# A change to a kernel

A Trainium2 kernel in raw Bass. Each change is traced through the code before it is run; then its result is given, and at the end why.

## The inputs

From the reference program:

~~~python
kernel_name = 'mk_sandwich_d2_jaxref_r8_55eb37'
~~~

The reference program's inputs, by name, type and shape:

~~~text
L0_attn_x: float32 [2, 1024, 256]
L0_attn_wq: float32 [256, 256]
L0_attn_wk: float32 [256, 64]
L0_attn_wv: float32 [256, 64]
L0_attn_wo: float32 [256, 256]
L0_ffn_W_fc: float32 [1024, 256]
L0_ffn_W_proj: float32 [256, 1024]
L1_attn_W_in: float32 [256, 1216]
L1_attn_W_out: float32 [512, 256]
L1_attn_dt_bias: float32 [64]
L1_attn_A_log: float32 [64]
L1_attn_D_param: float32 [64]
L1_attn_B_bias: float32 [64, 64]
L1_attn_C_bias: float32 [64, 64]
L1_attn_rope_freqs: float32 [64, 32]
L1_attn_norm_w: float32 [512]
L1_ffn_factors: float32 [8, 256, 256]
L1_ffn_bias: float32 [256]
~~~

## The kernel

This version passes the check below. Parts that the changes do not touch are left out, as marked.

~~~python
from contextlib import ExitStack
import numpy as np
import concourse.bass as bass
# ... lines 4 to 10 stand in the diff
P = 128
BLOCKS = 4
ARENA = 43392
C = 256
KC = C // P
EPS_LN = 1e-5
H0, G0, D0, WIN = 16, 4, 16, 32
# ... lines 18 to 21 left out
MAX_BANKS = (0, 1, 5)
EPS_FF = float(np.finfo(np.float32).eps)
HID, GROUP = 1024, 64
HK = HID // P
HEADS, HD, NS = 64, 8, 64
DI = HEADS * HD
ROT = NS // 2
EPS_SS = 1e-6
Q = 64
# ... lines 31 to 36 stand in the diff
        if n <= 4:
# ... lines 38 to 42 left out
    for i in range(-2, NT + 1):
# ... lines 44 to 64 left out
                plan.append(units[at_u]); at_u += 1
# ... lines 66 to 71 stand in the diff
    def take(self, *shape, dt=F32, parts=P):
        n = int(np.prod(shape))
        words = n if dt == F32 else (n + 1) // 2
        flat = self.region[0:parts, self.used:self.used + words]
        self.used += words
        if dt != F32:
            flat = flat.bitcast(dt)
        assert self.used <= self.region.shape[1], self.used
        if len(shape) == 1:
            return flat
        names = "abcdef"[:len(shape)]
        return flat.rearrange(f"p ({' '.join(names)}) -> p {' '.join(names)}", **dict(zip(names, shape)))
def build(nc, x, wq, wk, wv, wo, w_fc, w_proj, w_in, w_out, dt_bias, a_log, d_param, b_bias, c_bias, freqs, norm_w,
          factors, bias, ident_d, cos_d, sin_d, masks_d, reset_d, pick_d, spread_d, steps_d, heads_d, out):
    NB, T, _ = x.shape
    NT = T // P
    plan = attention_plan(NT)
    npieces = sum(s[0] == "max" for s in plan)
    nunits = sum(s[0] == "score" for s in plan)
    ctx = ExitStack()
    with ctx:
        def sb(name, shape, dt=F32):
            return ctx.enter_context(nc.sbuf_tensor(name, shape, dt))
        def sem(name):
            return ctx.enter_context(nc.semaphore(name))
        PS = ctx.enter_context(nc.psum_tensor("PS", [P, 8, 512], F32))
        def psb(bank, n=1):
            return PS[:, bank, :].bitcast(BF16)
        ident = sb("ident", [P, P])
# ... lines 101 to 111 left out
        fsum = sb("fsum", [P, KC, C])
        bias_s = sb("bias_s", [P, C])
        dtb = sb("dtb", [P, HEADS])
        dpar = sb("dpar", [P, HEADS])
        rate = sb("rate", [P, 1])
        pick = sb("pick", [P, 2, 64])
        spread = sb("spread", [P, PAIRS + P])
        rows = sb("rows", [P, 4, PAIRS])
        X = sb("X", [P, NT, C])
        S = sb("S", [P, NT, C])
        XN = S
        XT = sb("XT", [P, KC, T])
# ... lines 124 to 133 stand in the diff
        region = sb("region", [P, ARENA])
        sbl = sb
        arena = Arena(region)
        def sb(name, shape, dt=F32):
            return arena.take(*shape[1:], dt=dt, parts=shape[0])
# ... lines 139 to 168 left out
        arena = Arena(region)
# ... lines 170 to 173 left out
        w1T = arena.take(KC, HID)
        w2T = arena.take(HK, C)
        fac = arena.take(KC, RANK, C)
        w1T_d = nc.dram_tensor("w1T_scratch", (P, KC * HID), F32, kind="Internal").ap()
        w2T_d = nc.dram_tensor("w2T_scratch", (P, HK * C), F32, kind="Internal").ap()
        onesc = sbl("onesc", [P, 1])
        touch = sbl("touch", [P, 1])
        gs = sbl("gs", [P, NT])
        arena = Arena(region)
        arena.used = spare_at
        FE = arena.take(3, 8, P, dt=BF16, parts=PAIRS)
        ones_b = arena.take(T, dt=BF16)
        steps_f = arena.take(T)[0:112]
        heads_f = arena.take(4 * P)
        assert arena.used <= attention_used
        arena.used = attention_used
        XF = arena.take(NT, C)
        arena.used = attention_used
        TW = arena.take(2, 2048)
# ... lines 193 to 200 left out
        arena = Arena(region)
# ... lines 202 to 208 left out
        BCD = arena.take(NT, 3 * NS)
# ... lines 210 to 226 left out
        arena.used = shared
# ... lines 228 to 239 left out
        arena.used = max(arena.used, setup_used, prep_used)
# ... lines 241 to 245 left out
        steps = arena.take(T, dt=BF16)
# ... lines 247 to 254 stand in the diff
        masks_f = arena.take(2 * P + H0 * WIN)
        bb = arena.take(2, 2, NS, parts=PAIRS)
        fr = arena.take(2, ROT, parts=PAIRS)
        ex = arena.take(4, 2, 2, ROT, parts=PAIRS)
        FR = arena.take(2, ROT, parts=PAIRS)
        FP = arena.take(3, 2, ROT, dt=BF16, parts=PAIRS)
        alog = arena.take(1)
        assert arena.used <= small_at + PAIRS * P // 2, arena.used - small_at
        arena.used = shared
# ... lines 264 to 271 left out
# ... lines 272 to 277 stand in the diff
# ... lines 278 to 283 left out
        s_qxt = sem("qx_transposed")
        s_qt = sem("qt_ready")
        s_sm = sem("max_scores_ready")
        s_smu = sem("max_scores_used")
# ... lines 288 to 291 left out
        s_ol = sem("local_out_ready")
# ... lines 293 to 295 left out
        s_mr = sem("max_rows_placed")
        s_st = sem("scores_ready")
        s_p = sem("probs_ready")
        s_pv = sem("probs_used")
        s_og = sem("out_copied")
# ... lines 301 to 306 left out
        s_s = sem("block_out_ready")
        s_res = sem("residual_done")
        s_out = sem("stored")
# ... lines 310 to 316 stand in the diff
        s_wtp = sem("ternary_transposed")
        s_wtc = sem("ternary_copied")
        s_wts = sem("ternary_stored")
        s_w1 = sem("ff_weights_loaded")
# ... lines 321 to 325 left out
        s_hs = sem("hidden_squares_summed")
        s_qs = sem("mean_squares_ready")
# ... lines 328 to 330 left out
        s_in = sem("in_proj_ready")
        s_inc = sem("in_proj_copied")
# ... lines 333 to 356 left out
        s_fz = sem("turn_weights_loaded")
        s_fzz = sem("turn_weights_zeroed")
        s_kw = sem("loop_constants_loaded")
        s_kc = sem("loop_constants_ready")
# ... lines 361 to 365 left out
        s_nz = sem("negative_turn_weights_ready")
# ... lines 367 to 384 left out
        s_yd = sem("pair_out_added")
# ... lines 386 to 391 left out
# ... lines 392 to 398 stand in the diff
        NCONST = 2
# ... lines 400 to 405 stand in the diff
            xv = lambda b: x[b:b + 1].rearrange("o (t p) c -> p (o t) c", p=P)
            sp.dma_start(X[:], xv(0)).then_inc(s_x, 16)
# ... lines 408 to 430 left out
            def loop_constants():
# ... lines 432 to 439 left out
                for k in range(4):
                    for q in range(3):
                        r = 32 * q + 8 * k
                        sp.dma_start(FZ[r:r + 8].rearrange("r (i k) c -> r k i c", k=4)[:, k], rates[k, q]).then_inc(s_fz, 16)
                sp.dma_start(parts_d[:, 3, :], ones_b).then_inc(s_fz, 16)
            for b in range(NB):
                for i in range(NT):
                    sp.wait_ge(s_ms, b * NT + i + 1)
# ... lines 448 to 463 stand in the diff
                sp.dma_start(parts_d[:, 0:3, :], LP).then_inc(s_lps, 16)
                sp.wait_ge(s_lps, (b + 1) * 16)
                sp.wait_ge(s_fz, 13 * 16)
# ... lines 467 to 494 left out
# ... lines 495 to 507 stand in the diff
                pool.wait_ge(s_w, 16 * NLOAD)
                nc.gpsimd.memset(FZ, 0.0)
                nc.gpsimd.memset(FE, 0.0)
                pool.drain()
# ... lines 512 to 519 stand in the diff
# ... lines 520 to 541 left out
            def ternary_weights():
# ... lines 543 to 588 left out
                for z in (UI, US, DEC):
# ... lines 590 to 599 stand in the diff
                    nc.gpsimd.memset(vt[:, :, :, D0 + 1:], 0.0)
                    pool.drain()
# ... lines 602 to 611 stand in the diff
                    pool.wait_ge(s_qxt, b * NT + max(i - 1, 0))
                    nc.gpsimd.tensor_tensor(touch[:], onesc[:], onesc[:], ALU.mult)
# ... lines 614 to 617 left out
                    ):
                        src = part[:, r, H0:20, :].unsqueeze(2)
                        last = nc.gpsimd.tensor_copy(dst, src)
                    qx = QX[:, r, 0:H0]
                    for dst, part in ((qx[:, :, 3:4, :], SP2), (qx[:, :, 4:5, :], SP2), (qx[:, :, 5:6, :], SP3)):
                        nc.gpsimd.tensor_copy(dst, part[:, r, 0:H0, :].unsqueeze(2))
                    pool.drain().then_inc(s_qx, 1)
# ... lines 625 to 636 stand in the diff
                nc.gpsimd.tensor_tensor(LS[64:128], LS[64:128], LQ[64:128, 0], ALU.subtract)
# ... lines 638 to 641 left out
                def slots(it):
                    for k in range(4):
                        n, r = it * 4 + k, k % 2
                        pool.wait_ge(s_pm, at(b, n))
                        nc.gpsimd.tensor_tensor(PB1[:, r], PB1[:, r], PB2, ALU.add).then_inc(s_bb, 1)
                slots(0)
# ... lines 648 to 653 stand in the diff
                for i in range(lo, hi):
                    act.wait_ge(s_xtp, b * BLOCKS * NT + block * NT + i + 1)
                    nc.scalar.copy(XT[:, :, i * P:(i + 1) * P],
                                   PS[:, 6 + i % 2, 0:KC * P].rearrange("p (k t) -> p k t", k=KC)).then_inc(s_xt, 1)
            act.wait_ge(s_first, 16 * NFIRST)
# ... lines 659 to 683 stand in the diff
# ... lines 684 to 712 left out
                for step in plan:
                    kind, i = step[:2]
                    if kind == "score":
# ... lines 716 to 721 stand in the diff
                        nc.scalar.activation(PLE[:], PL[:], ACT.Exp).then_inc(s_ple, 1)
                    elif kind == "local3":
                        act.wait_ge(s_ol, b * NT + i + 1)
# ... lines 725 to 734 left out
                    elif kind == "out2":
                        act.wait_ge(s_att, b * NT + i + 1)
                        nc.scalar.mul(ATT[:], PS[:, 6, 0:KC * P].rearrange("p (k t) -> p k t", k=KC), 0.5).then_inc(s_atc, 1)
                    elif kind == "out3":
# ... lines 739 to 747 stand in the diff
# ... lines 748 to 751 left out
                        if k > 0:
                            act.wait_ge(s_hh, b * 16 + u)
# ... lines 754 to 761 stand in the diff
                        nc.scalar.copy(YF[:, c], PS[:, 5 + c, :]).then_inc(s_yfc, 1)
                    act.wait_ge(s_wts, 32 * half)
                    for j in range(2):
# ... lines 765 to 776 stand in the diff
# ... lines 777 to 859 left out
                for i in range(NT + 2):
# ... lines 861 to 872 left out
                    if i > 1:
                        n = i - 2
                        act.wait_ge(s_so, b * NT + n + 1)
                        nc.scalar.copy(S[:, n, :], PS[:, 4 + n % 2, 0:C]).then_inc(s_s, 1)
# ... lines 877 to 883 stand in the diff
                    nc.vector.bn_stats(bst[:, i, :], src[:, i, :])
                dve.drain()
# ... lines 886 to 926 stand in the diff
                for i in range(lo, hi):
# ... lines 928 to 940 stand in the diff
# ... lines 941 to 945 left out
                    bc = lambda t, a, e: t[:, i, a:e].unsqueeze(1).to_broadcast([P, 20, e - a])
# ... lines 947 to 961 left out
                for step in plan:
# ... lines 963 to 996 left out
                    elif kind == "out1":
# ... lines 998 to 1007 left out
                        for n, (o, a) in enumerate(((og, AG), (ol, AL))):
                            nc.vector.tensor_tensor(a[:].rearrange("p (g h d) -> p g h d", g=G0, h=HPG), o[:, :, :, 0:D0],
                                             RG[:, n, :].rearrange("p (g h) -> p g h",
                                                                   g=G0).unsqueeze(3).to_broadcast([P, G0, HPG, D0]), ALU.mult)
                        dve.drain()
# ... lines 1013 to 1021 stand in the diff
                        nc.vector.tensor_reduce(fsum[:], fac.rearrange("p k r e -> p k e r"), AX, ALU.add).then_inc(s_fs, 1)
# ... lines 1023 to 1035 stand in the diff
                nc.vector.tensor_tensor(BSQ, BCD[:, :, 0:2 * NS], BCD[:, :, 0:2 * NS], ALU.mult)
# ... lines 1037 to 1039 left out
                nc.vector.tensor_scalar(var[:, 0:2 * NT], var[:, 0:2 * NT], 1.0 / NS, EPS_SS, ALU.mult, ALU.add)
# ... lines 1041 to 1048 stand in the diff
                dve.drain()
# ... lines 1050 to 1125 left out
                    slots(it, False, False)
# ... lines 1127 to 1156 stand in the diff
            mm = nc.tensor.matmul
# ... lines 1158 to 1195 stand in the diff
                        pe.wait_ge(s_qk, b * NT + max(i - 1, 0))
# ... lines 1197 to 1230 left out
                for step in plan:
# ... lines 1232 to 1276 left out
                    elif kind == "score":
# ... lines 1278 to 1282 left out
                        pe.wait_ge(s_p, b * nunits + max(u - 1, 0))
                        o = PS[:, 2 + u % 2, :]
                        last = mm(o, KT[:, g, j * P:(j + 1) * P], QT[:, g * HPG:(g + 1) * HPG, i * P:(i + 1) * P],
                                  start=True, stop=j != i)
# ... lines 1287 to 1292 stand in the diff
                    elif kind == "out1":
                        pe.wait_ge(s_og, b * NT + i + 1)
# ... lines 1295 to 1309 left out
                    elif kind == "out3":
                        pe.wait_ge(s_atc, b * NT + i + 1)
# ... lines 1312 to 1325 stand in the diff
                        u = half * HK + k
                        pe.wait_ge(s_rl, b * 16 + max(u - 3, 0))
                        for c in range(KC):
# ... lines 1329 to 1336 stand in the diff
                        for k in range(HK):
                            last = mm(PS[:, 5 + c, :], w2T[:, k, c * P:(c + 1) * P],
                                      hT[:, k, half * 512:(half + 1) * 512], start=k == 0, stop=k == HK - 1)
                        last.then_inc(s_yf, 1)
                    pe.wait_ge(s_hs, b * 2 + half + 1)
                    for i in range(half * 4, half * 4 + 4):
                        last = mm(PS[:, 4, i:i + 1], HQ[:, 0, (i % 4) * P:(i % 4 + 1) * P], onesc[:], start=True, stop=True)
                    last.then_inc(s_qs, 1)
                    pe.wait_ge(s_yfc, b * 4 + half * 2 + 2)
                    for j in range(2):
                        for i in range(2):
                            for c in range(KC):
# ... lines 1349 to 1356 stand in the diff
                                  start=c == 0, stop=c == KC - 1)
                    last.then_inc(s_in, 1)
                def project_x(i):
                    if i == 2:
                        pe.wait_ge(s_inc, (b + 1) * NT)
                    if i > 3:
                        pe.wait_ge(s_xc, b * NT + i - 3)
                    for c in range(KC):
# ... lines 1365 to 1372 stand in the diff
                    last = tr(PS[:, 4 + i // 4, (i % 4) * P:(i % 4 + 1) * P],
# ... lines 1374 to 1486 left out
                def slots(it, first, last_):
                    for k in range(4):
# ... lines 1489 to 1501 left out
                        elif not last_:
# ... lines 1503 to 1509 stand in the diff
                pe.wait_ge(s_mv0, (b + 1) * 4 * 16)
                for k in range(3):
                    if k:
                        pe.wait_ge(s_t1, b * PAIRS + k)
# ... lines 1514 to 1522 left out
                for i in range(NT + 2):
# ... lines 1524 to 1536 left out
                    if i > 1:
                        n = i - 2
                        pe.wait_ge(s_gtc, b * NT + n + 1)
                        pe.wait_ge(s_s, b * BLOCKS * NT + 2 * NT + max(n - 1, 0))
# ... lines 1541 to 1551 stand in the diff
# ... lines 1552 to 1563 left out
        ident=np.eye(P, dtype=np.float32), cos=by_tile(cos), sin=by_tile(sin), masks=masks,
# ... lines 1565 to 1569 left out
        steps=np.concatenate([
            np.where(r[0:64, None] > np.arange(T)[None, :] % Q, NEG, 0.0),
            np.where(r[0:48, None] % 16 == np.arange(T)[None, :] // Q, -1.0, 0.0),
        ], axis=0).astype(np.float32),
        heads=np.stack([(r[:, None] >= 96) & ((r[:, None] - 96) // 8 == k) & (r[:, None] % 4 < 3)
                        & (r[:, None] % 8 // 4 == r[None, :] // 64) for k in range(4)], axis=1
                       ).reshape(P, 4 * P).astype(np.float32))
# ... lines 1577 to 1597 left out
~~~

## The check

Each version is built for the chip and then run in the instruction-level simulator with its race detector on. The run must end, and the outputs must be finite and agree with the reference within bounds. A version can fail by a data race, a semaphore race, a deadlock, NaN or inf, wrong values, a read of memory that it has not written, or a refusal by the build. The simulator fills memory that was never written with NaN and refuses most reads of bytes that still belong to an earlier tile.

## Change 1, to the kernel above

~~~diff
--- before.py
+++ after.py
@@ -4,7 +4,6 @@
 from concourse import mybir
 F32 = mybir.dt.float32
 BF16 = mybir.dt.bfloat16
-I32 = mybir.dt.int32
 ALU = mybir.AluOpType
 ACT = mybir.ActivationFunctionType
 AX = mybir.AxisListType.X
@@ -31,6 +30,8 @@
 PAIRS = HEADS // 2
 ROUND = 1.5 * 2.0 ** 23
 RANK = 8
+ROOTS = ("att", "att_a", "ff_a", "att_b", "ff_b", "ffq_0", "ffo_0", "ss_0", "ffq_1", "ffo_1", "ss_1", "bc",
+         "gq_0", "go_0", "rk_0", "gq_1", "go_1", "rk_1", "out_0", "out_1")
 def attention_plan(NT):
     def pieces(i):
         n = i + 1
@@ -66,6 +67,10 @@
         if i + 2 < NT:
             plan.append(("split", i + 2))
     return plan
+def late_slot(step):
+    _, _, j, g = step
+    q = j * G0 + g
+    return q // 3 if q % 3 == 2 and q < 27 else None
 class Arena:
     def __init__(self, region):
         self.region, self.used = region, 0
@@ -124,10 +129,8 @@
         bst = sb("bst", [P, NT, 6])
         mv = sb("mv", [P, NT, 2])
         var = sb("var", [P, 2 * NT])
-        rs0 = sb("rs0", [P, 2 * NT])
-        nwt = sb("nwt", [P, 2, 2 * NT])
+        power = sb("power", [P, 2 * NT])
         rstd = sb("rstd", [P, 2 * NT])
-        seed = sb("seed", [P, 2 * NT], I32)
         coef = sb("coef", [P, NT])
         mcoef = sb("mcoef", [P, 4, NT])
         carried = sb("carried", [P, NT])
@@ -247,8 +250,8 @@
         FZ = arena.take(PAIRS, P, dt=BF16)
         small_at = arena.used
         NFZ = arena.take(PAIRS, P, dt=BF16)
-        whole = arena.take(2, P, dt=BF16, parts=1)
-        ones_r = arena.take(512, dt=BF16, parts=1)
+        whole = arena.take(2, P, dt=BF16, parts=96)
+        ones_r = arena.take(512, dt=BF16, parts=96)
         heads = arena.take(4, P, dt=BF16)
         loop_used = arena.used
         arena.used = small_at
@@ -272,6 +275,8 @@
         s_wb = sem("bf16_identity_ready")
         s_one = sem("constants_set")
         s_x = sem("x_loaded")
+        s_va = sem("variance_ready")
+        s_rt = sem("root_ready")
         s_xn = sem("xn_ready")
         s_xtp = sem("xn_transposed")
         s_xt = sem("xt_ready")
@@ -310,7 +315,6 @@
         s_ex = sem("row_params_expanded")
         s_zero = sem("zero_backgrounds")
         s_sq = sem("gated_squares_ready")
-        s_rp = sem("row_params_ready")
         s_na = sem("decay_rates_ready")
         s_fs = sem("factor_sum_ready")
         s_wq = sem("ternary_ready")
@@ -392,7 +396,8 @@
         s_f = sem("rank_out_ready")
         s_first = sem("attention_inputs_loaded")
         s_fac = sem("factors_loaded")
-        s_xf = sem("x_moved")
+        s_xr = sem("x_loaded_again")
+        s_w2 = sem("second_ff_weights_loaded")
         block = ctx.enter_context(nc.Block())
         NLOAD = 13
         NFIRST = 7
@@ -400,6 +405,8 @@
         LAST = PAIRS // 4 - 1
         def at(b, n, back=0):
             return b * PAIRS + (max(n - back, -1) + 1 if isinstance(n, int) else n - back + 1)
+        def rooted(b, name):
+            return b * len(ROOTS) + ROOTS.index(name) + 1
         @block.sync
         def _(sp):
             row = lambda v, n: v.rearrange("(o n) -> o n", o=1).to_broadcast([P, n])
@@ -448,16 +455,20 @@
                     for j in range(3):
                         sp.dma_start(QT[SPLIT + j:SPLIT + j + 1, :, i * P:(i + 1) * P],
                                      MS[j * H0:(j + 1) * H0, :]).then_inc(s_mr, 16)
+                    if b > 0 and i == 1:
+                        sp.wait_ge(s_qxt, (b + 1) * NT)
+                        sp.wait_ge(s_wts, 32)
+                        sp.dma_start(w1T.rearrange("p k h -> p (k h)"), w1T_d).then_inc(s_w1, 16)
+                if b > 0:
+                    sp.wait_ge(s_mr, (b + 1) * NT * 48)
+                    sp.wait_ge(s_ol, (b + 1) * NT)
+                    sp.dma_start(w2T.rearrange("p k c -> p (k c)"), w2T_d).then_inc(s_w2, 16)
                 if b == 0:
                     loop_constants()
-                sp.wait_ge(s_s, b * BLOCKS * NT + NT)
                 if b == 0:
+                    sp.wait_ge(s_s, NT)
                     sp.dma_start(fac[:, 0], factors[:, 0:P, :].rearrange("r p e -> p r e")).then_inc(s_fac, 16)
                     sp.dma_start(fac[:, 1], factors[:, P:, :].rearrange("r p e -> p r e")).then_inc(s_fac, 16)
-                else:
-                    sp.wait_ge(s_wts, 32)
-                    sp.dma_start(w1T.rearrange("p k h -> p (k h)"), w1T_d).then_inc(s_w1, 16)
-                    sp.dma_start(w2T.rearrange("p k c -> p (k c)"), w2T_d).then_inc(s_w1, 16)
                 sp.wait_ge(s_s, b * BLOCKS * NT + 2 * NT)
                 sp.dma_start(RST, reset_d).then_inc(s_rst, 16)
                 sp.wait_ge(s_lp, b + 1)
@@ -495,13 +506,19 @@
                 if b + 1 < NB:
                     sp.wait_ge(s_gg, b * NT + 1)
                     sp.dma_start(XF, xv(b + 1)).then_inc(s_x, 16)
-                sp.wait_ge(s_res, b + 1)
-                sp.dma_start(out[b:b + 1].rearrange("o (t p) c -> p (o t) c", p=P), X[:]).then_inc(s_out, 16)
-            sp.wait_ge(s_out, 16 * NB)
+                result = out[b:b + 1].rearrange("o (t p) c -> p (o t) c", p=P)
+                for g in range(2):
+                    sp.wait_ge(s_res, 2 * b + g + 1)
+                    sp.dma_start(result[:, 4 * g:4 * g + 4], X[:, 4 * g:4 * g + 4]).then_inc(s_out, 16)
+                if b + 1 < NB:
+                    sp.wait_ge(s_out, 32 * (b + 1))
+                    sp.dma_start(X[:], xv(b + 1)).then_inc(s_xr, 16)
+            sp.wait_ge(s_out, 32 * NB)
         @block.gpsimd
         def _(pool):
             nc.gpsimd.memset(rate[0:64], 1.0)
             nc.gpsimd.memset(onesc[:], 1.0)
+            nc.gpsimd.memset(power[:], -0.5)
             pool.drain().then_inc(s_zero, 1)
             def loop_constants():
                 pool.wait_ge(s_qxt, NT)
@@ -512,8 +529,10 @@
                 for j in range(2):
                     nc.gpsimd.memset(FE[:, 0, 4 * j + 3, 64 * j:64 * j + ROT], 0.25)
                 nc.gpsimd.memset(ones_b, 1.0)
-                nc.gpsimd.memset(whole[:, 0], ROUND)
-                nc.gpsimd.memset(whole[:, 1], -ROUND)
+                nc.gpsimd.memset(whole, 0.0)
+                pool.drain()
+                nc.gpsimd.memset(whole[0:1, 0], ROUND)
+                nc.gpsimd.memset(whole[0:1, 1], -ROUND)
                 nc.gpsimd.memset(ones_r, 1.0)
                 pool.drain().then_inc(s_fzz, 1)
                 for w in range(2):
@@ -590,10 +609,10 @@
                     nc.gpsimd.memset(z, 0.0)
                     pool.drain()
                 pool.drain().then_inc(s_zero, 1)
-            for b in range(NB):
-                pool.wait_ge(s_out, b * 16)
-                nc.gpsimd.tensor_tensor(touch[:], onesc[:], onesc[:], ALU.mult)
-                pool.drain()
+            def root(b, name, dst, lo=0, hi=NT):
+                pool.wait_ge(s_va, rooted(b, name))
+                nc.gpsimd.tensor_tensor(dst[:, lo:hi], var[:, lo:hi], power[:, lo:hi], ALU.pow).then_inc(s_rt, 1)
+            def attention_constants():
                 nc.gpsimd.memset(KT[SPLIT:SPLIT + 3, :, :], 1.0)
                 pool.drain()
                 for vt in (V, VW):
@@ -602,10 +621,9 @@
                     nc.gpsimd.memset(vt[:, :, :, D0:D0 + 1], 1.0)
                     pool.drain()
                 pool.drain().then_inc(s_one, 1)
-                if b > 0:
-                    pool.wait_ge(s_x, (b + 1) * 16)
-                    nc.gpsimd.tensor_tensor(X[:], XF, onesc[:].unsqueeze(2).to_broadcast([P, NT, C]), ALU.mult)
-                    pool.drain().then_inc(s_xf, 1)
+            attention_constants()
+            for b in range(NB):
+                root(b, "att", rstd)
                 for i in range(NT):
                     r = i % 2
                     pool.wait_ge(s_spl, b * NT + i + 1)
@@ -625,12 +643,22 @@
                 if b == 0:
                     loop_constants()
                     ternary_weights()
+                root(b, "att_a", coef, 0, NT - 2)
+                root(b, "ff_a", rstd, 0, NT - 2)
+                root(b, "att_b", coef, NT - 2, NT)
+                root(b, "ff_b", rstd, NT - 2, NT)
                 for half in range(2):
                     for k in range(1, HK):
                         pool.wait_ge(s_hq, b * 16 + half * HK + k + 1)
                         nc.gpsimd.tensor_tensor(HQ[:, 0], HQ[:, 0], HQ[:, k], ALU.add)
                         pool.drain()
                     pool.drain().then_inc(s_hs, 1)
+                for half in range(2):
+                    g = slice(4 * half, 4 * half + 4)
+                    root(b, f"ffq_{half}", rstd, g.start, g.stop)
+                    root(b, f"ffo_{half}", coef, g.start, g.stop)
+                    root(b, f"ss_{half}", rstd, g.start, g.stop)
+                root(b, "bc", rstd, 0, 2 * NT)
                 pool.wait_ge(s_lp, b + 1)
                 nc.gpsimd.tensor_tensor(LQ[64:128, 0], LS[64:128], onesc[64:128].to_broadcast([HEADS, T]), ALU.mult)
                 pool.drain()
@@ -648,6 +676,12 @@
                 with pool.Fori(1, LAST) as it:
                     slots(it)
                 slots(LAST)
+                if b + 1 < NB:
+                    pool.wait_ge(s_yd, (b + 1) * PAIRS)
+                    attention_constants()
+                for name, dst, g in (("gq_0", rstd, 0), ("go_0", coef, 0), ("rk_0", rstd, 0), ("gq_1", rstd, 1),
+                                     ("go_1", coef, 1), ("rk_1", rstd, 1), ("out_0", coef, 0), ("out_1", coef, 1)):
+                    root(b, name, dst, 4 * g, 4 * g + 4)
         @block.scalar
         def _(act):
             def transposed_input(b, block, lo=0, hi=NT):
@@ -659,25 +693,25 @@
             nc.scalar.copy(identb[:], ident[:])
             nc.scalar.copy(masks[:], masks_f)
             nc.scalar.mul(nident[:], ident[:], -1.0).then_inc(s_wb, 1)
-            def late_constants():
-                act.wait_ge(s_wtp, 1)
-                nc.scalar.copy(rows[:], PS[:, 4, 0:4 * PAIRS].rearrange("p (k r) -> p k r", k=4)).then_inc(s_rp, 1)
-                act.wait_ge(s_kw, 16 * NCONST)
-                act.wait_ge(s_zero, 2)
-                nc.scalar.copy(steps[0:112], steps_f)
-                nc.scalar.copy(heads, heads_f.rearrange("p (k c) -> p k c", k=4)).then_inc(s_kc, 1)
-                act.drain()
-                act.wait_ge(s_fz, 13 * 16)
-                dst = [w1T.rearrange("p k h -> p (k h)"), w2T.rearrange("p k c -> p (k c)")]
-                for u in range(8):
-                    act.wait_ge(s_wtp, u + 1)
-                    nc.scalar.copy(dst[u // 4][:, (u % 4) * 512:(u % 4 + 1) * 512], PS[:, u % 4, :]).then_inc(s_wtc, 1)
-                act.wait_ge(s_wtc, 8)
-                act.dma_start(w1T_d, dst[0]).then_inc(s_wts, 16)
-                act.dma_start(w2T_d, dst[1]).then_inc(s_wts, 16)
-                nc.scalar.activation(rate[64:128], alog[64:128], ACT.Exp)
-                act.drain()
-                nc.scalar.mul(rate[64:128], rate[64:128], -1.0).then_inc(s_na, 1)
+            weights = [w1T.rearrange("p k h -> p (k h)"), w2T.rearrange("p k c -> p (k c)")]
+            def late_constants(n):
+                act.wait_ge(s_wtp, n + 1)
+                src = PS[:, MAX_BANKS[n % 3], :]
+                if n == 0:
+                    nc.scalar.copy(rows[:], src[:, 0:4 * PAIRS].rearrange("p (k r) -> p k r", k=4)).then_inc(s_wtc, 1)
+                    act.wait_ge(s_kw, 16 * NCONST)
+                    act.wait_ge(s_zero, 2)
+                    nc.scalar.copy(steps[0:112], steps_f)
+                    nc.scalar.copy(heads, heads_f.rearrange("p (k c) -> p k c", k=4)).then_inc(s_kc, 1)
+                    act.drain()
+                    act.wait_ge(s_fz, 13 * 16)
+                else:
+                    u = n - 1
+                    nc.scalar.copy(weights[u // 4][:, (u % 4) * 512:(u % 4 + 1) * 512], src).then_inc(s_wtc, 1)
+                if n == 8:
+                    act.wait_ge(s_wtc, 9)
+                    act.dma_start(w1T_d, weights[0]).then_inc(s_wts, 16)
+                    act.dma_start(w2T_d, weights[1]).then_inc(s_wts, 16)
             for b in range(NB):
                 transposed_input(b, 0)
                 act.wait_ge(s_one, b + 1)
@@ -716,6 +750,8 @@
                         act.wait_ge(s_st, b * nunits + u + 1)
                         act.wait_ge(s_pv, b * nunits + max(u - 2 * G0 + 1, 0))
                         nc.scalar.activation(PB[:, u % (2 * G0), :], PS[:, 2 + u % 2, :], ACT.Exp).then_inc(s_p, 1)
+                        if b == 0 and i == NT - 1 and late_slot(step) is not None:
+                            late_constants(late_slot(step))
                         u += 1
                     elif kind == "local2":
                         act.wait_ge(s_slu, b * NT + i + 1)
@@ -739,9 +775,10 @@
                         act.wait_ge(s_wo, b * NT + i + 1)
                         nc.scalar.copy(S[:, i, :], PS[:, 7, 0:C]).then_inc(s_s, 1)
                 if b == 0:
-                    late_constants()
-                transposed_input(b, 1, 0, NT // 2)
-                s0 = b * BLOCKS * NT + NT
+                    nc.scalar.activation(rate[64:128], alog[64:128], ACT.Exp)
+                    act.drain()
+                    nc.scalar.mul(rate[64:128], rate[64:128], -1.0).then_inc(s_na, 1)
+                transposed_input(b, 1, 0, 4)
                 for half in range(2):
                     for k in range(HK + 1):
                         u = half * HK + k
@@ -754,8 +791,11 @@
                             act.wait_ge(s_qs, b * 2 + half)
                             nc.scalar.activation(HQ[:, k - 1], hT[:, k - 1, half * 512:(half + 1) * 512],
                                                  ACT.Square).then_inc(s_hq, 1)
-                    if half == 0:
-                        transposed_input(b, 1, NT // 2, NT)
+                        if half == 0 and k in (5, 7):
+                            transposed_input(b, 1, k - 1, k + 1)
+                    if b == 0 and half == 1:
+                        act.wait_ge(s_fz, 13 * 16)
+                        nc.scalar.mul(NFZ[0:96], FZ[0:96], -1.0).then_inc(s_nz, 1)
                     for c in range(KC):
                         act.wait_ge(s_yf, b * 4 + half * 2 + c + 1)
                         act.wait_ge(s_y, b * 4 + half * 2)
@@ -765,12 +805,11 @@
                         act.wait_ge(s_y, b * 4 + half * 2 + j + 1)
                         i = half * 4 + 2 * j
                         nc.scalar.copy(S[:, i:i + 2, :].rearrange("p t c -> p (t c)"), PS[:, (7, 5)[j], :]).then_inc(s_s, 2)
-                transposed_input(b, 2)
-                act.wait_ge(s_fz, 13 * 16)
-                nc.scalar.mul(NFZ[0:96], FZ[0:96], -1.0).then_inc(s_nz, 1)
-                for i in range(NT):
-                    act.wait_ge(s_in, b * NT + i + 1)
-                    nc.scalar.copy(BCD[:, i, :], PS[:, 2 + i % 2, 0:3 * NS]).then_inc(s_inc, 1)
+                for g in range(2):
+                    transposed_input(b, 2, 4 * g, 4 * g + 4)
+                    for i in range(4 * g, 4 * g + 4):
+                        act.wait_ge(s_in, b * NT + i + 1)
+                        nc.scalar.copy(BCD[:, i, :], PS[:, 2 + i % 2, 0:3 * NS]).then_inc(s_inc, 1)
                 def copy_x(i):
                     act.wait_ge(s_ix, b * NT + i + 1)
                     nc.scalar.copy(XS[:, i, :], PS[:, i % 4, :]).then_inc(s_xc, 1)
@@ -877,7 +916,7 @@
                 transposed_input(b, 3)
         @block.vector
         def _(dve):
-            def moments(src, arrived=None, lo=0, hi=NT):
+            def moments(src, lo=0, hi=NT, arrived=None):
                 for i in range(lo, hi):
                     if arrived is not None:
                         dve.wait_ge(s_s, arrived + i + 1)
@@ -886,41 +925,27 @@
                 for i in range(lo, hi):
                     nc.vector.bn_aggr(mv[:, i, :], bst[:, i, :])
                 dve.drain()
-            def root(dst, lo=0, hi=NT):
+            def root():
+                dve.drain().then_inc(s_va, 1)
+            def variance(lo=0, hi=NT):
+                nc.vector.tensor_scalar(var[:, lo:hi], mv[:, lo:hi, 1], EPS_LN, None, ALU.add)
+                root()
+            def scaled_variance(lo, hi):
                 w = slice(lo, hi)
-                nc.vector.tensor_scalar(seed[:, w], var[:, w].bitcast(I32), 1, None, ALU.logical_shift_right)
-                nc.vector.tensor_scalar(nwt[:, 1, w], var[:, w], -0.5, None, ALU.mult)
+                nc.vector.tensor_tensor(var[:, w], rstd[:, w], rstd[:, w], ALU.mult)
                 dve.drain()
-                nc.vector.tensor_scalar(rs0[:, w].bitcast(I32), seed[:, w], -1, 0x5F3759DF, ALU.mult, ALU.add)
+                nc.vector.tensor_tensor(var[:, w], var[:, w], mv[:, w, 1], ALU.mult)
                 dve.drain()
-                for step in range(3):
-                    nc.vector.tensor_tensor(nwt[:, 0, w], rs0[:, w], rs0[:, w], ALU.mult)
-                    dve.drain()
-                    nc.vector.tensor_tensor(nwt[:, 0, w], nwt[:, 0, w], nwt[:, 1, w], ALU.mult)
-                    dve.drain()
-                    nc.vector.scalar_tensor_tensor(dst[:, w] if step == 2 else rs0[:, w], nwt[:, 0, w], 1.5,
-                                                   rs0[:, w], ALU.add, ALU.mult)
-                    dve.drain()
-            def norm_input(X=X, lo=0, hi=NT):
-                moments(X, None, lo, hi)
-                nc.vector.tensor_scalar(var[:, lo:hi], mv[:, lo:hi, 1], EPS_LN, None, ALU.add)
-                dve.drain()
-                root(rstd, lo, hi)
+                nc.vector.tensor_scalar(var[:, w], var[:, w], EPS_LN, None, ALU.add)
+                root()
+            def normalized(b, name, X=X, lo=0, hi=NT):
+                dve.wait_ge(s_rt, rooted(b, name))
                 for i in range(lo, hi):
                     nc.vector.tensor_scalar(XN[:, i, :], X[:, i, :], mv[:, i, 0:1], rstd[:, i:i + 1], ALU.subtract,
                                             ALU.mult).then_inc(s_xn, 1)
-            def norm_output(block, rms=False, lo=0, hi=NT):
+            def added(b, name, block, lo, hi, rms=False):
                 w = slice(lo, hi)
-                if rms:
-                    nc.vector.tensor_tensor(var[:, w], rstd[:, w], rstd[:, w], ALU.mult)
-                    dve.drain()
-                    nc.vector.tensor_tensor(var[:, w], var[:, w], mv[:, w, 1], ALU.mult)
-                    dve.drain()
-                    nc.vector.tensor_scalar(var[:, w], var[:, w], EPS_LN, None, ALU.add)
-                else:
-                    nc.vector.tensor_scalar(var[:, w], mv[:, w, 1], EPS_LN, None, ALU.add)
-                dve.drain()
-                root(coef, lo, hi)
+                dve.wait_ge(s_rt, rooted(b, name))
                 if rms:
                     nc.vector.tensor_tensor(coef[:, w], coef[:, w], rstd[:, w], ALU.mult)
                     dve.drain()
@@ -928,13 +953,18 @@
                     nc.vector.scalar_tensor_tensor(X[:, i, :], S[:, i, :], coef[:, i:i + 1], X[:, i, :], ALU.mult, ALU.add)
                 nc.vector.tensor_tensor(mcoef[:, block, w], mv[:, w, 0], coef[:, w], ALU.mult)
                 dve.drain()
-            def first_norms(b, lo, hi):
-                moments(S, b * BLOCKS * NT, lo, hi)
-                norm_output(0, False, lo, hi)
-                norm_input(X, lo, hi)
+            def attention_norms(b, lo, hi, g):
+                moments(S, lo, hi, b * BLOCKS * NT)
+                variance(lo, hi)
+                added(b, f"att_{g}", 0, lo, hi)
+                moments(X, lo, hi)
+                variance(lo, hi)
+                normalized(b, f"ff_{g}", X, lo, hi)
             for b in range(NB):
                 dve.wait_ge(s_x, (b + 1) * 16)
-                norm_input(XF if b else X)
+                moments(XF if b else X)
+                variance()
+                normalized(b, "att", XF if b else X)
                 dve.wait_ge(s_first, 16 * NFIRST)
                 for i in range(NT):
                     r = i % 2
@@ -1013,9 +1043,9 @@
                         dve.wait_ge(s_att, b * NT + i)
                         nc.vector.tensor_tensor(AG2[:], AG[:], AL[:], ALU.add).then_inc(s_at, 1)
                         if i == NT - 2:
-                            dve.wait_ge(s_xf, b)
-                            first_norms(b, 0, NT - 2)
-                first_norms(b, NT - 2, NT)
+                            dve.wait_ge(s_xr, b * 16)
+                            attention_norms(b, 0, NT - 2, "a")
+                attention_norms(b, NT - 2, NT, "b")
                 for u in range(2 * HK):
                     if b == 0 and u == HK:
                         dve.wait_ge(s_fac, 32)
@@ -1023,13 +1053,18 @@
                     dve.wait_ge(s_rl, b * 16 + u + 1)
                     nc.vector.tensor_tensor(hT[:, u % HK, (u // HK) * 512:(u // HK + 1) * 512], RL[:, u % 2],
                                             RL[:, u % 2], ALU.mult).then_inc(s_hh, 1)
-                dve.wait_ge(s_qs, (b + 1) * 2)
-                nc.vector.tensor_scalar(var[:, 0:NT], PS[:, 4, 0:NT], 1.0 / HID, EPS_FF, ALU.mult, ALU.add)
-                dve.drain()
-                root(rstd)
-                moments(S, b * BLOCKS * NT + NT)
-                norm_output(1, rms=True)
-                norm_input()
+                for half in range(2):
+                    lo, hi = 4 * half, 4 * half + 4
+                    dve.wait_ge(s_qs, b * 2 + half + 1)
+                    nc.vector.tensor_scalar(var[:, lo:hi], PS[:, 4, lo:hi], 1.0 / HID, EPS_FF, ALU.mult, ALU.add)
+                    root()
+                    moments(S, lo, hi, b * BLOCKS * NT + NT)
+                    dve.wait_ge(s_rt, rooted(b, f"ffq_{half}"))
+                    scaled_variance(lo, hi)
+                    added(b, f"ffo_{half}", 1, lo, hi, rms=True)
+                    moments(X, lo, hi)
+                    variance(lo, hi)
+                    normalized(b, f"ss_{half}", X, lo, hi)
                 dve.wait_ge(s_inc, (b + 1) * NT)
                 nc.vector.tensor_tensor(DTA, BCD[:, :, 2 * NS:], dtb[:].unsqueeze(1).to_broadcast([P, NT, HEADS]),
                                         ALU.add).then_inc(s_ab, 1)
@@ -1041,8 +1076,8 @@
                 dve.wait_ge(s_lg, b + 1)
                 nc.vector.scalar_tensor_tensor(DT[:, :, 0], DTA, 1e-30, DTE, ALU.max, ALU.add)
                 nc.vector.scalar_tensor_tensor(DT[:, :, 1], DTA, 1e-30, DTE, ALU.max, ALU.add).then_inc(s_dt, 1)
-                dve.drain()
-                root(rstd, 0, 2 * NT)
+                root()
+                dve.wait_ge(s_rt, rooted(b, "bc"))
                 dve.wait_ge(s_dtt, b + 1)
                 dve.wait_ge(s_rst, (b + 1) * 16)
                 nc.vector.tensor_tensor_scan(CUM, RST, PS[:, 4:6, :].rearrange("p k t -> p (k t)"), 0.0, ALU.mult, ALU.add).then_inc(s_cum, 1)
@@ -1127,30 +1162,57 @@
                 slots(LAST, False, True)
                 mixing(PAIRS - 1, 3)
                 pair_outputs(PAIRS - 2)
-                for i in range(NT):
+                def gate(i):
                     dve.wait_ge(s_sz, b * NT + i + 1)
                     nc.vector.tensor_tensor(XS[:, i, :], XS[:, i, :], SZ[:, i % 2], ALU.mult).then_inc(s_gg, 1)
-                dve.wait_ge(s_sq, (b + 1) * NT)
-                nc.vector.tensor_scalar(var[:, 0:NT], gs[:], 1.0 / DI, EPS_SS, ALU.mult, ALU.add)
-                dve.drain()
-                root(rstd)
-                moments(S, b * BLOCKS * NT + 2 * NT)
-                norm_output(2, rms=True)
-                norm_input()
-                for i in range(NT):
-                    dve.wait_ge(s_f, b * NT + i + 1)
-                    nc.vector.scalar_tensor_tensor(S[:, i, :], PS[:, i % 2, 0:C], RANK ** -0.5, bias_s[:],
-                                                   ALU.mult, ALU.add).then_inc(s_s, 1)
-                dve.drain()
-                moments(S)
-                norm_output(3)
-                nc.vector.tensor_tensor(mcoef[:, 0:2], mcoef[:, 0:2], mcoef[:, 2:4], ALU.add)
-                dve.drain()
-                nc.vector.tensor_tensor(carried[:], mcoef[:, 0], mcoef[:, 1], ALU.add)
-                dve.drain()
-                for i in range(NT):
-                    last = nc.vector.tensor_scalar(X[:, i, :], X[:, i, :], carried[:, i:i + 1], None, ALU.subtract)
-                last.then_inc(s_res, 1)
+                def gated_mean_square(lo, hi):
+                    dve.wait_ge(s_sq, b * NT + hi)
+                    nc.vector.tensor_scalar(var[:, lo:hi], gs[:, lo:hi], 1.0 / DI, EPS_SS, ALU.mult, ALU.add)
+                    root()
+                def rank_out(lo, hi):
+                    for i in range(lo, hi):
+                        dve.wait_ge(s_f, b * NT + i + 1)
+                        nc.vector.scalar_tensor_tensor(S[:, i, :], PS[:, i % 4, 0:C], RANK ** -0.5, bias_s[:],
+                                                       ALU.mult, ALU.add).then_inc(s_s, 1)
+                    dve.drain()
+                def result(g, lo, hi):
+                    added(b, f"out_{g}", 3, lo, hi)
+                    nc.vector.tensor_tensor(mcoef[:, 0:2, lo:hi], mcoef[:, 0:2, lo:hi], mcoef[:, 2:4, lo:hi], ALU.add)
+                    dve.drain()
+                    nc.vector.tensor_tensor(carried[:, lo:hi], mcoef[:, 0, lo:hi], mcoef[:, 1, lo:hi], ALU.add)
+                    dve.drain()
+                    for i in range(lo, hi):
+                        last = nc.vector.tensor_scalar(X[:, i, :], X[:, i, :], carried[:, i:i + 1], None, ALU.subtract)
+                    last.then_inc(s_res, 1)
+                arrived = b * BLOCKS * NT + 2 * NT
+                for i in range(6):
+                    gate(i)
+                gated_mean_square(0, 4)
+                gate(6)
+                moments(S, 0, 4, arrived)
+                dve.wait_ge(s_rt, rooted(b, "gq_0"))
+                scaled_variance(0, 4)
+                gate(7)
+                added(b, "go_0", 2, 0, 4, rms=True)
+                moments(X, 0, 4)
+                variance(0, 4)
+                normalized(b, "rk_0", X, 0, 4)
+                gated_mean_square(4, 8)
+                moments(S, 4, 8, arrived)
+                dve.wait_ge(s_rt, rooted(b, "gq_1"))
+                scaled_variance(4, 8)
+                added(b, "go_1", 2, 4, 8, rms=True)
+                moments(X, 4, 8)
+                variance(4, 8)
+                rank_out(0, 4)
+                normalized(b, "rk_1", X, 4, 8)
+                moments(S, 0, 4)
+                variance(0, 4)
+                result(0, 0, 4)
+                rank_out(4, 8)
+                moments(S, 4, 8)
+                variance(4, 8)
+                result(1, 4, 8)
                 dve.drain()
         @block.tensor
         def _(pe):
@@ -1158,38 +1220,41 @@
             tr = nc.tensor.transpose
             pe.wait_ge(s_first, 16 * NFIRST)
             pe.wait_ge(s_wb, 1)
-            def late_constants():
-                pe.wait_ge(s_smu, npieces)
-                pe.wait_ge(s_p, nunits)
-                pe.wait_ge(s_og, NT)
-                pe.wait_ge(s_ex, 1)
-                for k in range(4):
-                    last = tr(PS[:, 4, k * PAIRS:(k + 1) * PAIRS], ex[:, k].rearrange("r h f i -> r (h f i)"), ident[0:PAIRS, 0:PAIRS])
+            def late_constants(n):
+                if n == 0:
+                    pe.wait_ge(s_smu, npieces)
+                    pe.wait_ge(s_ex, 1)
+                    for k in range(4):
+                        last = tr(PS[:, MAX_BANKS[0], k * PAIRS:(k + 1) * PAIRS], ex[:, k].rearrange("r h f i -> r (h f i)"), ident[0:PAIRS, 0:PAIRS])
+                    last.then_inc(s_wtp, 1)
+                    return
                 pe.wait_ge(s_wq, 1)
-                for u in range(8):
-                    if u >= 4:
-                        pe.wait_ge(s_wtc, u - 3)
-                    for q in range(4):
-                        if u < 4:
-                            k, h = u // 2, (u % 2) * 4 + q
-                            src = TW[:, 0, h * C + k * P:h * C + (k + 1) * P]
-                        else:
-                            h, k = (u - 4) * 2 + q // 2, q % 2
-                            src = TW[:, 1, k * HID + h * P:k * HID + (h + 1) * P]
-                        last = tr(PS[:, u % 4, q * P:(q + 1) * P], src, ident[:])
-                    last.then_inc(s_wtp, 1)
+                if n >= 3:
+                    pe.wait_ge(s_wtc, n - 2)
+                u = n - 1
+                for q in range(4):
+                    if u < 4:
+                        k, h = u // 2, (u % 2) * 4 + q
+                        src = TW[:, 0, h * C + k * P:h * C + (k + 1) * P]
+                    else:
+                        h, k = (u - 4) * 2 + q // 2, q % 2
+                        src = TW[:, 1, k * HID + h * P:k * HID + (h + 1) * P]
+                    last = tr(PS[:, MAX_BANKS[n % 3], q * P:(q + 1) * P], src, ident[:])
+                last.then_inc(s_wtp, 1)
             def transpose_input(b, block, lo=0, hi=NT):
                 for i in range(lo, hi):
-                    if block == 1 and i == 1:
-                        pe.wait_ge(s_s, b * BLOCKS * NT + NT)
+                    if block in (1, 2) and i == 1:
+                        pe.wait_ge(s_s, b * BLOCKS * NT + block * NT)
                     pe.wait_ge(s_xn, b * BLOCKS * NT + block * NT + i + 1)
                     pe.wait_ge(s_xt, b * BLOCKS * NT + block * NT + max(i - 1, 0))
                     for k in range(KC):
                         last = tr(PS[:, 6 + i % 2, k * P:(k + 1) * P], XN[:, i, k * P:(k + 1) * P], ident[:])
                     last.then_inc(s_xtp, 1)
+            def transposed(b, block, hi=NT):
                 pe.wait_ge(s_xt, b * BLOCKS * NT + block * NT + hi)
             for b in range(NB):
                 transpose_input(b, 0)
+                transposed(b, 0)
                 for i in range(NT + 2):
                     if i < NT:
                         bank = PS[:, 4 + i % 2, :]
@@ -1287,6 +1352,8 @@
                         if j == i:
                             last = mm(o, identb[:], maskk.unsqueeze(1).to_broadcast([P, HPG, P]), start=False, stop=True)
                         last.then_inc(s_st, 1)
+                        if b == 0 and i == NT - 1 and late_slot(step) is not None:
+                            late_constants(late_slot(step))
                         u += 1
                     elif kind == "last":
                         out_products(len(units) // G0 - 1)
@@ -1312,14 +1379,12 @@
                         for k in range(KC):
                             last = mm(PS[:, 7, 0:C], ATT[:, k, :], wo_s[:, k, :], start=k == 0, stop=k == KC - 1)
                         last.then_inc(s_wo, 1)
+                transpose_input(b, 1, 0, 4)
+                transposed(b, 1, 4)
                 if b == 0:
-                    late_constants()
-                transpose_input(b, 1, 0, NT // 2)
-                if b == 0:
-                    pe.wait_ge(s_rp, 1)
-                    pe.wait_ge(s_wtc, 8)
+                    pe.wait_ge(s_wtc, 9)
                 else:
-                    pe.wait_ge(s_w1, b * 32)
+                    pe.wait_ge(s_w1, b * 16)
                 s0 = b * BLOCKS * NT + NT
                 for half in range(2):
                     for k in range(HK):
@@ -1329,8 +1394,10 @@
                             last = mm(PS[:, u % 4, :], w1T[:, c, k * P:(k + 1) * P],
                                       XT[:, c, half * 512:(half + 1) * 512], start=c == 0, stop=c == KC - 1)
                         last.then_inc(s_h, 1)
-                    if half == 0:
-                        transpose_input(b, 1, NT // 2, NT)
+                        if half == 0 and k in (4, 6):
+                            transpose_input(b, 1, k, k + 2)
+                    transposed(b, 1)
+                    pe.wait_ge(s_w2, b * 16)
                     pe.wait_ge(s_hh, b * 16 + (half + 1) * HK)
                     pe.wait_ge(s_s, s0 + half * 4)
                     for c in range(KC):
@@ -1349,8 +1416,7 @@
                                 last = tr(PS[:, (7, 5)[j], i * C + c * P:i * C + (c + 1) * P],
                                           YF[:, c, (2 * j + i) * P:(2 * j + i + 1) * P], ident[:])
                         last.then_inc(s_y, 1)
-                transpose_input(b, 2)
-                for i in range(NT):
+                def project_steps(i):
                     pe.wait_ge(s_inc, b * NT + max(i - 1, 0))
                     for c in range(KC):
                         last = mm(PS[:, 2 + i % 2, 0:3 * NS], XT[:, c, i * P:(i + 1) * P], w_in_s[:, c, 2 * DI:],
@@ -1365,8 +1431,13 @@
                         last = mm(PS[:, i % 4, :], XT[:, c, i * P:(i + 1) * P], w_in_s[:, c, DI:2 * DI], start=c == 0,
                                   stop=c == KC - 1)
                     last.then_inc(s_ix, 1)
-                for i in range(3):
-                    project_x(i)
+                for g in range(2):
+                    transpose_input(b, 2, 4 * g, 4 * g + 4)
+                    transposed(b, 2, 4 * g + 4)
+                    for i in range(4 * g, 4 * g + 4):
+                        project_steps(i)
+                    for i in ((0, 1), (2,))[g]:
+                        project_x(i)
                 pe.wait_ge(s_w, 16 * NLOAD)
                 pe.wait_ge(s_dt, b + 1)
                 for i in range(NT):
@@ -1503,7 +1574,7 @@
                             phases(it + 1, k - 1)
                         if not (first and k == 0):
                             turn_outputs(n - 1, k + 3)
-                pe.wait_ge(s_nz, b + 1)
+                pe.wait_ge(s_nz, 1)
                 pe.wait_ge(s_fz, 13 * 16)
                 pe.wait_ge(s_fzz, 2)
                 pe.wait_ge(s_kc, 1)
@@ -1541,11 +1612,14 @@
                         for k in range(4):
                             last = mm(PS[:, 4 + n % 2, 0:C], GT[:, n % 2, k, :], w_out_s[:, k, :], start=k == 0, stop=k == 3)
                         last.then_inc(s_so, 1)
-                transpose_input(b, 3)
                 for i in range(NT):
-                    pe.wait_ge(s_s, b * BLOCKS * NT + 3 * NT + max(i - 1, 0))
+                    if i % 4 == 0:
+                        transpose_input(b, 3, i, i + 4)
+                    if i >= 4:
+                        pe.wait_ge(s_s, b * BLOCKS * NT + 3 * NT + i - 3)
+                    transposed(b, 3, i + 1)
                     for c in range(KC):
-                        last = mm(PS[:, i % 2, 0:C], XT[:, c, i * P:(i + 1) * P], fsum[:, c, :], start=c == 0, stop=c == KC - 1)
+                        last = mm(PS[:, i % 4, 0:C], XT[:, c, i * P:(i + 1) * P], fsum[:, c, :], start=c == 0, stop=c == KC - 1)
                     last.then_inc(s_f, 1)
 def constants(T):
     t = np.arange(T, dtype=np.float32)
~~~

### Trace

1. The hunks in order.
 - `I32` goes; `ROOTS` (20 names) and `late_slot` arrive.
 - `power` replaces `rs0`, `nwt` and `seed`; `whole` and `ones_r` get 96 partitions.
 - Semaphores `s_va`, `s_rt`, `s_xr`, `s_w2` are added; `s_rp` and `s_xf` are removed.
 - SP: earlier `w1T`/`w2T` reloads, stores in two halves, and an X reload.
 - Pool: every root by `pow`; `attention_constants` moves ahead.
 - ACT: `late_constants(n)` runs between score units; transposes are split in groups; `NFZ` is made once.
 - DVE: norms in halves and a reordered tail.
 - PE: the matching late constants on `MAX_BANKS`, grouped transposes, rank output on banks `i % 4`.

2. Do the root handshakes pair? DVE raises `s_va` in the order att; att_a, ff_a, att_b, ff_b; ffq_0, ffo_0, ss_0, ffq_1, ffo_1, ss_1; bc; gq_0, go_0, rk_0, gq_1, go_1, rk_1, out_0, out_1. That is `ROOTS` exactly, and Pool calls `root` in the same order. `rooted(1,"att")` = 21 follows 20. In the tail, `variance(4, 8)` raises rk_1 before `rank_out(0, 4)` and the wait comes afterwards; no later `var` write precedes it. Each `var` slice is rewritten only after its `s_rt` wait.

3. Who writes `power`? `memset(power[:], -0.5)`, all 16 columns, with a `pool.drain()` before any root. The root's operands are all fp32 in SBUF, so no PSUM operand reaches Pool. `var` has eps added, so the base is positive. `s_va` sits on a DVE drain, which waits for idle. For "bc" the width is 16, matching `power`, `var` and `rstd`.

4. Late constants. With i = 7, q = j*4+g, slots arise at q = 2, 5, ..., 26, giving n = 0..8: nine slots on both engines. Banks run 0, 1, 5, 0, 1, 5, 0, 1, 5. At n = 3 PE waits `s_wtc` 1 (the n = 0 copy of bank 0); at n = 8 it waits 6 (the n = 5 copy of bank 5). `s_smu` = npieces frees the maximum banks. ACT reads after `s_wtp` n+1. `rows` now counts in `s_wtc`, so the total is 9, and both the stores and PE wait for 9.

5. Do `w1T` and `w2T` land on live attention data? For b > 0 SP waits `s_qxt` (b+1)*NT and later `s_mr` and `s_ol`. Is the first wait at i == 1 a cycle? QX is filled in a per-tile loop that Pool runs before its later work, and the PE loop over NT + 2 stands before the plan, so `s_qxt` appears to be complete before the score steps. For b = 0, `w2T` is written at n = 5..8; the position of tile 7's local step is in left-out lines. That point stays undecided.

6. FF transposes. After k = 4 PE transposes tiles 4 and 5; ACT copies them at k = 5. Tiles 6 and 7 come after k = 6, tile 6 waiting `s_xt` 8+5, met by ACT's k = 5 copies; ACT's k = 5 needs `s_h` 6, which PE issues before k = 6. `transposed(b, 1)` then precedes bank 6's use by `5 + c`. XT columns 512 and up are not read in half 0. No cycle.

7. Mean squares in bank 4. DVE now reads `PS[:, 4, 0:4]` after `s_qs` b*2+1, while PE in half 1 writes columns 4..7 of the same bank. Does anything put that read before the write? PE waits `s_hh` 16, `s_yf` work, `s_hs` 2; DVE's read follows its 16th `s_hh`. None of these comes after the read, so the order is by time only. Bytes are disjoint, and 16 matmuls of 512 columns plus the Pool sum lie between `s_hh` 16 and the write, while the tiny read is DVE's next instruction. The Trainium skill's PSUM page calls two engines in one bank and quadrant at the same time a collision even for disjoint columns. A simultaneous access is improbable here, but a checker that orders by bank alone would object. The values are right either way: a `start=True` matmul clears bits, not data.

8. Block 2 in groups. PE transposes 0..3, waits `s_xt`, projects steps 0..3 on banks 2 and 3, then x 0 and 1 on banks 0 and 1. ACT takes the same order for the transposes and steps. At i == 1 PE waits `s_s` for 16, so bank 7 is free of ACT's S copy. `XN = S`: DVE overwrites S[0:4] after `added` reads them; ACT's tiles 4..7 are disjoint. BCD is written after `s_in`, which PE raises after all its reads of YF and hT.

9. DVE tail. After gates 0..5 it waits `s_sq` b*NT+4; SZ's two slots let ACT reach square 3. Gate 6 follows, then `s_s` for tile 3, whose ACT trip is i = 5. `rank_out(0, 4)` waits `s_f` 1..4 and PE needs only rk_0 for those. At i = 4 PE transposes after rk_1, then waits `s_s` +1, freeing bank 0. Progress holds.

10. X and XF. X tiles 0..3 are stored after `s_res` 2b+1, the rest after 2b+2; the reload waits `s_out` 32(b+1), and DVE waits `s_xr` b*16 before the first `added`. Between those, DVE reads XF. Ordered.

11. `NFZ` is written once, in half 1. The assert bounds the setup tensors within `PAIRS * P // 2` = 2048 words, NFZ's own width. `alog` is read before FF and `ex` at n = 0. FZ below and `heads` above it are also kept for all b. `s_nz` 1 fits a single increment. The zero rows of `whole` are set and drained before row 0, so 96-row products keep their sums.

12. `attention_constants` for b+1 after `s_yd` writes KT, V and VW while XS and SZ live. Their overlay is in left-out lines, so no conflict can be shown.

13. Forecast: handshakes, counts and bank rotation close. The riskiest new access is DVE's read of bank 4 beside PE's half-1 writes: disjoint columns, separated by PE's 16 matmuls and the `s_hs` wait, though not by a semaphore. Should the checker compare by bank, a data race comes first. A pass is somewhat likelier.

Verdict before the run: it passes the check (chance of passing: 58 in 100).

### Result

The version failed with a data race.

~~~text
PsumBankConflict: PSUM bank conflict (core 0): PE WRITE(PS) and the earlier DVE READ(PS) both use PSUM bank 4, partitions 0-31, and nothing orders them: the earlier instruction is DVE instruction #417 and engine PE is only synchronized with DVE instructions through #416.
Prior Instruction I-4726 : DVE TensorScalarPtr wait:S[mean_squares_ready]>=1 out=[dt.float32@var_set:[[16, 128], [1, 4]]] in=[dt.float32@PS_set+2048:[[4096, 128], [1, 4]], 0.0009765625, 0.00000011920928955078125] op0=AluOpType.mult reverse0=False op1=AluOpType.add reverse1=False apply_transpose=False is_tensor_scalar_addr=False is_scalar_tensor_tensor=False is_tensor_tensor_scan=False negate_second_output=False 
Current Instruction I-9462 :  PE Matmult wait:S[hidden_squares_summed]>=2 out=[dt.float32@PS_set+2052:[[4096, 128], [1, 1]]] in=[dt.float32@onesc_set:[[1, 128], [1, 1]], dt.float32@region_set+8192:[[43392, 128], [1, 128]]] start_tensor_calc=True stop_tensor_calc=True tile_size=(128, 128) tile_position=(0, 0) 
~~~

## Trying a fix

Step 7 found it: PE's half-1 matmul into `PS[:, 4, i:i + 1]`, after `hidden_squares_summed` >= 2, is unordered with DVE #417, the half-0 read of bank 4; PE knows DVE only through #416. The drain raising `s_va` for `ffq_0` follows that read, so PE must wait there.

~~~diff
--- before.py
+++ after.py
@@ -1407,4 +1407,6 @@
                         last.then_inc(s_yf, 1)
                     pe.wait_ge(s_hs, b * 2 + half + 1)
+                    if half:
+                        pe.wait_ge(s_va, rooted(b, "ffq_0"))
                     for i in range(half * 4, half * 4 + 4):
                         last = mm(PS[:, 4, i:i + 1], HQ[:, 0, (i % 4) * P:(i % 4 + 1) * P], onesc[:], start=True, stop=True)
~~~

The wait asks for `s_va` >= 20b + 6, raised by the drain behind DVE #417. DVE reaches it with `s_qs` 2b+1 and sixteen `s_hh`, none needing the blocked write, so no cycle arises. Later `s_va` increments come from DVE in order, hence safe. The second read precedes `s_dt` in DVE order. What remains open is region overlays hidden in left-out lines: the `w1T`/`w2T` reloads and `attention_constants` for the next `b`. Chance of passing: 72 in 100.

The patched version failed with a data race.

~~~text
RaceCondition: Single-core race (core 0)
WRITE(region) without proper synchronization with prior op WRITE(region) that updates second_ff_weights_loaded to 16, but this WRITE only waited on second_ff_weights_loaded >= 0. The prior op is SDMA packets on HWDGE queue of SP (qSPDynamicHW) engines 0,1,2,3,4,5,6,7,8,9,10,11,12,13,14,15 (#236 on engine 0).
Prior Instruction I-273 :  SP DMACopy wait:S[local_out_ready]>=16 out=[dt.float32@region_set+16384:[[43392, 128], [1, 2048]]] in=[dt.float32@w2T_scratch_set:[[2048, 128], [1, 2048]]] queue=qSPDynamicHW mode=Copy oob_is_err=True cce_op=AluOpType.bypass single_packet=False ant_dge_precooked=True  update:S[second_ff_weights_loaded]+=16
[cut]
~~~

### A second try, on top of the first

The first try held: the bank 4 conflict is gone, and a fault it hid shows. I-273 is SP's reload of `w2T` at b = 1, waiting `local_out_ready` >= 16 and writing `region` elements 16384 to 18431. A later write to `region` has seen `second_ff_weights_loaded` only at 0; the message is cut before naming it. `s_ol` is raised before the `local3` and `out1` to `out3` steps end, so the writer is likely one of their SBUF copies or an exp of a late score unit. Only PE waits for `s_w2`, in half 0. The change dropped the wait for `s_s` at b * BLOCKS * NT + NT before the reload. That count follows every attention write; waits at each writer would need left-out lines. The `w1T` reload drew no report.

~~~diff
--- before.py
+++ after.py
@@ -462,5 +462,5 @@
                 if b > 0:
                     sp.wait_ge(s_mr, (b + 1) * NT * 48)
-                    sp.wait_ge(s_ol, (b + 1) * NT)
+                    sp.wait_ge(s_s, b * BLOCKS * NT + NT)
                     sp.dma_start(w2T.rearrange("p k c -> p (k c)"), w2T_d).then_inc(s_w2, 16)
                 if b == 0:
~~~

The eighth `s_s` of block 0 follows all of ACT's attention copies and, through `s_at` and the output products, DVE's writes, so the reload comes after them. Writers after the FF block follow PE's `s_w2` wait. No cycle: block 0 needs nothing from this DMA. The separate early `w1T` reload stays, and the many attention writes behind it passed unreported. The risk left is a fault later in b = 1, or wrong values. Chance of passing: 82 in 100.

The patched version passed the check.

The run confirms that both races are gone under the check; the patched version was not run on a chip. If the unprinted writer is the `local3` copy, the second patch adds more order than needed: the `w2T` reload now also waits for the last output projection, an overlap given up. Try 2 guessed its writer from left-out lines, and its "in half 0" is too narrow: `pe.wait_ge(s_w2, b * 16)` stands inside `for half in range(2):`.

## Why change 1 failed

For bank 4 the deciding rule is the Trainium skill's PSUM page: two engines in one bank and quadrant at the same time collide even at disjoint columns, so guard by bank and quadrant. Before the change, one `dve.wait_ge(s_qs, (b + 1) * 2)` put the whole read after both halves. The hazard is real on a chip, but 16 matmuls and Pool's sum make an actual overlap unlikely; not run.

For the reload the rule is that a count orders what precedes it. `s_ol` says that PE has finished the local products; ACT's `local3` starts with that same wait, so its work comes later. In batch 0, ACT fills `w2T` at n = 5 to 8, before the later exps into slots 3 to 7 of `PB` and before tile 7's output steps, and the values agree. That speaks against those writers and leaves as likely the exps of late score units into slots 0 to 2 of `PB`, whose place is in left-out lines. The former wait for `s_s` covered them.

The trace in hindsight. Step 7 wrote that the order is "by time only" but left "a checker that orders by bank alone would object" as a conditional, and step 13 let "PE's 16 matmuls and the `s_hs` wait" count as separation. A long gap does not satisfy a race detector. Step 7's closing claim, "The values are right either way", is also false for a real collision: the page that it cites says that colliding reads mostly return wrong data.

Step 5 listed the `s_mr` and `s_ol` waits before the `w2T` reload without asking what each count leaves out. The printed `act.wait_ge(s_ol, b * NT + i + 1)` under `local3` shows that ACT still has work to do once `s_ol` is full. Where its result lies is in left-out lines, so this second race could be suspected, not proven.

For bank 4 the printed code was enough. PE's last wait on DVE before the write is `pe.wait_ge(s_hh, b * 16 + (half + 1) * HK)`, and the read comes after DVE's sixteenth increment. With those facts a data race was the forecast, on every schedule, for a checker that follows ordering by bank.

To carry over. When one read of a PSUM bank after all its writes is split into halves, check that each early read is ordered by a semaphore before the other engine's next write to that bank and quadrant; disjoint columns and elapsed time are not an order. When a load into shared memory is moved earlier, check that its waits cover every earlier access to those bytes, including what a consumer does after the producer's count is full.
